# A change to a kernel

A Trainium2 kernel in raw Bass. Each change is traced through the code before it is run; then its result is given, and at the end why.

## The inputs

From the reference program:

~~~python
kernel_name = 'mk_cond_resid_d4_seqx_r4_e2dbf8'
~~~

The reference program's inputs, by name, type and shape:

~~~text
x: float32 [64, 64, 512]
itok_B_1_198: int32 [64]
itok_Bx257_0_4111: int32 [64, 257]
itok_B_37_3939: int32 [64]
itok_B_0_15: int32 [64]
itok_B_0_6: int32 [64]
L0_cond_weights: float32 [200, 64, 64]
L1_cond_Wq: float32 [512, 512]
L1_cond_Wk: float32 [256, 512]
L1_cond_Wv: float32 [256, 512]
L1_cond_Wo: float32 [512, 512]
L1_cond_q_norm_scale: float32 [64]
L1_cond_k_norm_scale: float32 [64]
L1_cond_k_blocks: float32 [4112, 4, 16, 64]
L1_cond_v_blocks: float32 [4112, 4, 16, 64]
L2_cond_W: float32 [16, 512, 512]
L2_cond_b: float32 [16, 512]
L3_cond_W: float32 [512, 512]
L3_cond_A: float32 [8, 16, 512]
L3_cond_Bm: float32 [8, 512, 16]
L3_cond_scalings: float32 [8]
~~~

## The kernel

This version passes the check below. Parts that the changes do not touch are left out, as marked.

~~~python
from contextlib import ExitStack
import concourse.bass as bass
from concourse import mybir
F32 = mybir.dt.float32
I32 = mybir.dt.int32
F32R = mybir.dt.float32r
BF16 = mybir.dt.bfloat16
ALU = mybir.AluOpType
ACT = mybir.ActivationFunctionType
AXX = mybir.AxisListType.X
NB, T, D = 64, 64, 512
PAIRS = NB // 2
P = 128
KC = D // P
H, G, HD = 8, 4, 64
GP = G // 2
BLOCK, NBLK, NPOOL = 16, 257, 4112
# ... lines 18 to 22 left out
CH = SPAN // 3
NCH = 3
WSLOTS = 5
NW = NB * WSLOTS
# ... lines 27 to 34 left out
E, NA, RANK, S0 = 16, 8, 16, 200
# ... lines 36 to 38 left out
SPLACE = NB * SLOTS // 3
# ... lines 40 to 50 left out
def at(tile, per_tile, i):
    return tile * per_tile + (i + 1)
def wait(eng, sem, value):
    if isinstance(value, int) and value <= 0:
        return
    eng.wait_ge(sem, value)
def wait_all(eng, passed, *pairs):
    for sem, value in pairs:
        wait(eng, sem, value)
    eng.sem_inc(passed, 1)
def exact_products(mm, out, pairs, start, stop):
    todo = [(l, r) for lh, ll, rh, rl in pairs for l, r in ((lh, rh), (lh, rl), (ll, rh))]
    for i, (l, r) in enumerate(todo):
        last = mm(out, l, r, start=start and i == 0, stop=stop and i == len(todo) - 1)
    return last
def build(nc, t, out):
    ctx = ExitStack()
    with ctx:
        def sb(name, shape, dt=F32):
            return ctx.enter_context(nc.sbuf_tensor(name, shape, dt))
        def sem(name):
            return ctx.enter_context(nc.semaphore(name))
        bank = [ctx.enter_context(nc.psum_tensor(f"bank{i}", [P, 512], F32)) for i in range(8)]
        x1_d = nc.dram_tensor("x1_scratch", [PAIRS, P, D], F32).ap()
        qt_d = nc.dram_tensor("qt_scratch", [PAIRS, P, D], F32).ap()
# ... lines 76 to 82 stand in the diff
        w0_v = t["w0"].rearrange("(s c) d -> s c d", c=T)
        w2_v = t["w2"].rearrange("(e p) f -> e p f", p=P)
        b2_v = t["b2"].unsqueeze(1).to_broadcast([E, T, D])
        ident = sb("ident", [P, P])
        mask = sb("mask", [P, MASKW])
        pm = sb("pm", [P, 1], I32)
        pmf = sb("pmf", [P, 1])
        idxT = sb("idxT", [CH, 2 * NCH, NB], I32)
# ... lines 91 to 97 stand in the diff
        NWL = KC * D * 2
# ... lines 99 to 107 stand in the diff
        s_const = sem("const_ready")
        s_small = sem("small_in")
# ... lines 110 to 126 left out
        s_wqh = sem("wqkv_high")
        s_wq = sem("wqkv_split")
# ... lines 129 to 134 stand in the diff
        s_ri = sem("norm_ready")
        s_xin = sem("x_in")
# ... lines 137 to 160 left out
        with pa:
            def sa(name, shape, dt=F32):
                return pa.enter_context(nc.sbuf_tensor(name, shape, dt))
            wlr = sa("wlr", [P, NWR])
            a_raw = wlr[:, NWL:NWL + KC * P]
            b_raw = wlr[:, NWL + KC * P:NWR]
# ... lines 167 to 170 left out
            X = sa("X", [P, D])
            X1 = sa("X1", [P, D])
            XTH = sa("XTH", [P, KC, P], F32R)
            XTL = sa("XTL", [P, KC, P], F32R)
# ... lines 175 to 178 left out
            KVR = sa("KVR", [P, KVW])
# ... lines 180 to 193 left out
            trig = sa("trig", [P, 5, PAIRS, HD // 2])
# ... lines 195 to 207 left out
            f257 = sa("f257", [NB, NW])
# ... lines 209 to 220 left out
            row21 = sa("row21", [NB, 1], I32)
            row5 = sa("row5", [NB, 1], I32)
            tabi21 = sa("tabi21", [NB, SLOTS], I32)
            tabi5 = sa("tabi5", [NB, WSLOTS], I32)
# ... lines 225 to 228 left out
            mr = [shared[:, i * NB * SLOTS:(i + 1) * NB * SLOTS] for i in range(WSLOTS - 1)] + [mr_last[:, :]]
            tab21 = sa("tab21", [NB, SLOTS])
# ... lines 231 to 242 stand in the diff
            def bodies(eng, body, between={}):
                cuts = sorted({1, PAIRS - 3, PAIRS - 2, PAIRS - 1, PAIRS} | set(between))
# ... lines 245 to 257 left out
            def in_turn(*parts):
                def run():
                    for part in parts:
                        part()
                return run
# ... lines 263 to 267 left out
            def _(dve):
                n = [0]
                def step(ins, name=None):
                    n[0] += 1
                    ins.then_inc(s_prep, 1)
                    if name:
                        PREP[name] = n[0]
                    dve.wait_ge(s_prep, n[0])
# ... lines 276 to 283 left out
                def angles(a, b):
# ... lines 285 to 299 left out
                    for k in range(2):
                        last = v.tensor_scalar(y[:, k], y[:, k], -3.1415925, None, ALU.max)
# ... lines 302 to 313 left out
                def indices():
# ... lines 315 to 394 left out
                    step(v.tensor_scalar(none, lw, 0.0, BIG, ALU.is_equal, ALU.mult))
                    step(v.tensor_scalar(some, lw, 0.0, BIG, ALU.is_gt, ALU.mult))
                    yield
                    step(v.scalar_tensor_tensor(idxT[:, NCH:2 * NCH, :].rearrange("p c b -> p (c b)"), lw, -1.0, none,
                                                ALU.add, ALU.add))
                    v.tensor_tensor(idxT[:, 0:NCH, :].rearrange("p c b -> p (c b)"), old, some, ALU.add
                                    ).then_inc(s_idx, 1)
                    yield
                    step(v.tensor_scalar(pns[:, :], pni[:, :], 4, 1, ALU.arith_shift_right, ALU.bitwise_and))
# ... lines 404 to 412 stand in the diff
                    dve.wait_ge(s_l0, at(q, 1, 0))
                    wait(dve, s_x1o, 16 * q)
                    wait(dve, s_xtp, q)
                    v.tensor_tensor(X1[:, :], bank[0][:, :], X[:, :], ALU.add).then_inc(s_x1, 1)
# ... lines 417 to 422 left out
                def rotated(p, a, b, q, which):
                    dst, tab = ((RT, tab1), (SW, tab2))[which - 1]
                    v.tensor_tensor(dst[:, a:b, :], QK[:, a:b, :],
                                    tab[:, q, bass.ds(p, 1), :].to_broadcast([P, b - a, HD]),
                                    ALU.mult).then_inc(s_rope, 1)
                def variance(a, b):
                    v.tensor_scalar(var[:, a:b], ss[:, a:b], 1.0 / HD, EPS, ALU.mult, ALU.add).then_inc(s_var, 1)
                def keys_then_queries(p):
# ... lines 431 to 434 left out
                    for dst, tab in (RTL, tab1), (SWL, tab2):
                        v.tensor_tensor(dst, QK[:, H:H + G, :], tab[:, 1, p:p + 1, :].to_broadcast([P, G, HD]),
                                        ALU.mult).then_inc(s_rope, 1)
                    v.tensor_reduce(ss[:, H:H + G], SQ[:, H:H + G, :], AXX, ALU.add).then_inc(s_rope, 1)
                    dve.wait_ge(s_rope, done + 3)
                    variance(H, H + G)
                    v.tensor_tensor(RTL[:, :, 0:hh], RTL[:, :, 0:hh], SWL[:, :, hh:HD], ALU.add).then_inc(s_rope, 1)
                    v.tensor_tensor(RTL[:, :, hh:HD], RTL[:, :, hh:HD], SWL[:, :, 0:hh], ALU.add).then_inc(s_rope, 1)
# ... lines 443 to 446 left out
                    v.tensor_tensor(X[:, 0:G * HD].rearrange("p (g d) -> p g d", g=G), RTL,
                                    riL[:, :].unsqueeze(2).to_broadcast([P, G, HD]), ALU.mult).then_inc(s_krl, 1)
                    dve.wait_ge(s_qe, p + 1)
                    v.tensor_reduce(ss[:, 0:H], SQ[:, 0:H, :], AXX, ALU.add).then_inc(s_rope, 1)
# ... lines 451 to 468 left out
                def body(p):
# ... lines 470 to 486 left out
                    v.tensor_scalar(var[:, :], ss[:, :], 1.0 / HD, EPS, ALU.mult, ALU.add).then_inc(s_var, 1)
# ... lines 488 to 491 left out
                def split(high, low, raw):
                    return v.tensor_tensor(low, raw, high.bitcast(F32), ALU.subtract)
                def weight_low(k):
                    dve.wait_ge(s_wqh, k + 1)
                    split(wqh[:, k, :], wql[:, k, :], wqkv[:, k, :]).then_inc(s_wq, 1)
# ... lines 497 to 514 left out
                def go_on(n_steps, of=None):
                    def run():
                        for _ in range(n_steps):
                            next(of or work)
                    return run
                def more_tables(a, b):
                    def run():
                        dve.wait_ge(s_sin, 2)
                        tables(a, b)
# ... lines 524 to 530 stand in the diff
                def scale_b():
# ... lines 532 to 540 stand in the diff
                between.update({7: more_tables(EARLY, 12), 9: more_tables(12, 16), 12: more_tables(16, 20),
# ... lines 542 to 550 stand in the diff
            def _(sp):
                sp.dma_start(cond[:, :], t["cond"].rearrange("(o b) -> o b", o=1)).then_inc(s_cond, 16)
                sp.dma_start(X[:, :], x_v[0]).then_inc(s_xin, 16)
                def blocks(q):
                    numbers = [sp.value_load(cond[0:1, bass.ds(q * 2 + half, 1)], min_val=0, max_val=S0 - 1)
                               for half in range(2)]
                    wait(sp, s_l0, q)
                    for half, number in enumerate(numbers):
                        part = slice(half * T, (half + 1) * T)
                        sp.dma_start(bd[part, part], w0_v[bass.ds(number, 1)]).then_inc(s_bd, 16)
# ... lines 561 to 563 left out
                sp.dma_start(kvb[0:T, :], t["kv2"][0, :].partition_broadcast(T)).then_inc(s_posin, 16)
                sp.dma_start(kvb[T:P, :], t["kv2"][1, :].partition_broadcast(T)).then_inc(s_posin, 16)
# ... lines 566 to 584 left out
                def body(p):
                    if has_pair(p + 2):
                        blocks(p + 2)
                    if has_pair(p + 1):
                        sp.wait_ge(s_x1, at(p + 1, 1, 0))
                        sp.dma_start(x1_d[bass.ds(p + 1, 1)], X1[:, :]).then_inc(s_x1o, 16)
                    if has_pair(p + 2):
                        sp.dma_start(X[:, :], x_v[bass.ds(p + 2, 1)]).then_inc(s_xin, 16)
                    if has_pair(p - 2) and not is_last(p - 1):
                        store_qt(p - 2)
                    if has_pair(p - 1):
# ... lines 596 to 600 left out
                        rows = X if is_last(p - 1) else KVR
                        sp.dma_start(kvd_v[bass.ds(p - 1, 1)], rows[:, :]).then_inc(s_kvo, 16)
# ... lines 603 to 614 left out
                def late_weights(*loads):
                    def run():
                        sp.wait_ge(s_lw, 3)
# ... lines 618 to 631 stand in the diff
            def _(pool):
                made = [0]
# ... lines 634 to 639 left out
                counting(pm[0:T, :], 0, 0, 1)
                counting(pm[T:P, :], 0, 0, 1)
# ... lines 642 to 707 left out
                for c in range(NCH):
                    pool.wait_ge(s_old_e[0][c], 16)
                    pool.indirect_dma_start(
                        out=KVE[:, c * KVW:(c + 1) * KVW], out_offset=None, in_=kv_d,
                        in_offset=bass.IndirectOffsetOnAxis(ap=idxs_e[:, 0, NCH + c:NCH + c + 1], axis=0),
                        bounds_check=NB * T - 1, oob_is_err=False).then_inc(s_new_e[0], 16)
            @block.scalar
            def _(act):
                def copy(dst, src):
                    return nc.scalar.activation(dst, src, ACT.Copy)
                def turned(q):
                    act.wait_ge(s_xtp, at(q, 1, 0))
                    wait(act, s_kvps, q)
                    copy(XTH[:, :, :].rearrange("p a b -> p (a b)"), bank[1][:, :]).then_inc(s_xth, 1)
                for k in range(KC):
                    act.dma_start(wqkv[:, k, :], t["wqkv"][k * P:(k + 1) * P, :]).then_inc(s_wqkv[k], 16)
                for k in range(KC):
                    act.wait_ge(s_wqkv[k], 16)
                    copy(wqh[:, k, :], wqkv[:, k, :]).then_inc(s_wqh, 1)
# ... lines 727 to 731 left out
                def late_high(i):
                    def run():
                        act.wait_ge(s_wlate, 16 * 6)
                        part = slice(i * 1024, (i + 1) * 1024)
                        copy(wlh[:, part], wlr[:, part]).then_inc(s_wlh, 1)
# ... lines 737 to 744 stand in the diff
                    bk = bank[6][:, 0:G * HD].rearrange("p (g d) -> p g d", g=G)
                    act.wait_ge(s_kvps, p + 1)
                    act.wait_ge(s_rope, 5 * p)
                    copy(QK[:, H:H + G, :], bk)
                    nc.scalar.activation(SQ[:, H:H + G, :], bk, ACT.Square).then_inc(s_kve, 1)
                    act.wait_ge(s_x1, PAIRS)
                    copy(X[:, G * HD:KVW], bank[6][:, G * HD:KVW]).then_inc(s_ve, 1)
# ... lines 752 to 762 left out
                def body(p):
                    if is_last(p):
                        return keys_then_queries(p)
                    if has_pair(p):
                        act.wait_ge(s_qps, at(p, 1, 0))
                        wait(act, s_rope, 5 * p)
# ... lines 769 to 775 left out
                    if has_pair(p - 1):
                        wait(act, s_qto, 16 * (p - 1))
                        act.wait_ge(s_qtp, at(p - 1, 1, 0))
                        copy(QT[:, :, :, :].rearrange("p b c t -> p c b t"),
                             bank[4][:, :].rearrange("p (c b t) -> p c b t", c=KC, b=2)).then_inc(s_qt, 1)
                    if has_pair(p):
                        act.wait_ge(s_var, at(p, 1, 0))
                        nc.scalar.activation(sd[:, :], var[:, :], ACT.Sqrt).then_inc(s_sd, 1)
# ... lines 784 to 790 stand in the diff
                def counts():
                    pe.wait_ge(s_prep, PREP["later"])
                    for i2 in range(WSLOTS):
                        for i in range(WSLOTS):
                            last = mm(bank[5][0:NB, i2 * BLOCK:(i2 + 1) * BLOCK],
                                      later[:, i, :].rearrange("p (b s) -> p b s", s=WSLOTS)[:, :, i2],
                                      v80b[:, i * BLOCK:(i + 1) * BLOCK], start=(i == 0), stop=(i == WSLOTS - 1))
                    last.then_inc(s_cnt, 1)
                def writers():
                    pe.wait_ge(s_prep, PREP["uc"])
                    for n in range(3):
                        for i in range(WSLOTS):
                            last = mm(bank[5 + n][0:NB, 0:SPLACE], uc[:, i, :, :].rearrange("p h u -> p (h u)"),
                                      mr[i][:, n * SPLACE:(n + 1) * SPLACE],
                                      start=(i == 0), stop=(i == WSLOTS - 1))
                        last.then_inc(s_lw, 1)
                def placed():
# ... lines 808 to 814 left out
                    for c in range(NCH):
                        last = nc.tensor.transpose(bank[6][0:CH, c * NB:(c + 1) * NB], flat_[:, c * CH:(c + 1) * CH],
                                                   ident[0:NB, 0:NB])
                    last.then_inc(s_placed, 1)
                middle = {0: lambda: l0(1), 19: counts, 21: writers, 23: placed}
                def l0(q):
                    pe.wait_ge(s_xin, at(q, 16, 15))
                    pe.wait_ge(s_bd, at(q, 32, 31))
                    wait(pe, s_x1, q)
                    mm(bank[0][:, :], bd[:, :], X[:, :], start=True, stop=True).then_inc(s_l0, 1)
                def xt(q):
                    pe.wait_ge(s_x1, at(q, 1, 0))
                    wait(pe, s_xt, q)
                    for k in range(KC):
                        last = nc.tensor.transpose(bank[1][:, k * P:(k + 1) * P], X1[:, k * P:(k + 1) * P],
# ... lines 830 to 837 left out
                def body(p):
                    if has_pair(p):
# ... lines 840 to 843 left out
                        for k in range(KC):
                            if isinstance(p, int) and p == 0:
                                pe.wait_ge(s_wq, k + 1)
                            last = exact_products(mm, bank[2][:, :], [(XTH[:, k, :], XTL[:, k, :], wqh[:, k, 0:512],
# ... lines 848 to 857 left out
                    if has_pair(p - 1):
                        pe.wait_ge(s_qr, at(p - 1, 1, 0))
                        wait(pe, s_qt, p - 1)
                        for c in range(KC):
                            last = nc.tensor.transpose(bank[4][:, c * P:(c + 1) * P],
                                                       QR[:, 2 * c:2 * c + 2, :].rearrange("p a b -> p (a b)"),
                                                       ident[:, :])
                        last.then_inc(s_qtp, 1)
# ... lines 866 to 876 left out
        with pb:
            def sbt(name, shape, dt=F32):
                return pb.enter_context(nc.sbuf_tensor(name, shape, dt))
# ... lines 880 to 892 left out
            rs = sbt("rs", [P, 8])
            rinv = sbt("rinv", [P, 8])
            W2 = [[sbt(f"W2{i}{b}", [P, KC * D]) for b in range(2)] for i in range(2)]
            XB1 = sbt("XB1", [P, D])
            XB2 = sbt("XB2", [P, D])
            XB3 = sbt("XB3", [P, D])
            BB = sbt("BB", [P, D])
            XBB = sbt("XBB", [P, D])
            XO = sbt("XO", [P, D])
# ... lines 902 to 910 stand in the diff
            s_old = s_old_e + [[sem(f"kv_old{i}_{c}") for c in range(NCH)] for i in range(2, 4)]
            s_new = s_new_e + [sem(f"kv_new{i}") for i in range(2, 4)]
# ... lines 913 to 935 left out
            s_l2 = sem("l2_done")
            s_x3 = sem("x3_ready")
# ... lines 938 to 946 stand in the diff
            s_xal = sem("xa_split")
            s_l3 = sem("l3_done")
# ... lines 949 to 958 left out
            def last_dense(p):
                return isinstance(p, int) and p == PAIRS
# ... lines 961 to 963 left out
            def _(pool):
# ... lines 965 to 969 left out
                def body(pr, attention, dense, adapted):
# ... lines 971 to 983 left out
                    def fresh(b):
                        k = 2 * pr.par + b
                        for c in range(NCH):
                            wait_all(pool, s_pass_pool, (s_old[k][c], at(pr.i, 16, 15)))
                            pool.indirect_dma_start(
                                out=KV[k][:, c, :], out_offset=None, in_=kv_d,
                                in_offset=bass.IndirectOffsetOnAxis(ap=idxs[k][:, NCH + c:NCH + c + 1], axis=0),
                                bounds_check=NB * T - 1, oob_is_err=False).then_inc(s_new[k], 16)
# ... lines 992 to 1005 left out
            def _(sp):
                def queries(pr):
                    wait(sp, s_s, 8 * (pr.n - 1))
                    sp.dma_start(QB[pr.par][:, :, :, :].rearrange("p b c t -> p (b c t)"),
                                 qt_d[bass.ds(pr.n, 1)]).then_inc(s_qin[pr.par], 16)
                def store(q):
                    sp.wait_ge(s_xo, at(q, 1, 0))
                    sp.dma_start(out_v[bass.ds(q, 1)], XO[:, :]).then_inc(s_ost, 16)
                def windows(pr):
                    for b in range(2):
                        k, n = 2 * pr.par + b, pr.n * 2 + b
                        m0 = sp.value_load(moff[0:1, bass.ds(n, 1)], min_val=0, max_val=A_MAX)
                        wait(sp, s_mx, 8 * (pr.n - 2) + 4 * (b + 1))
# ... lines 1019 to 1026 stand in the diff
                        ahead = pr.move(1 + b)
                        if not (isinstance(p, int) and ahead.n >= PAIRS):
                            for c in range(NCH):
                                wait(sp, s_old[2 * ahead.par + 1 - b][c], at(ahead.i, 16, 15))
                    def weights(b):
                        e = sp.value_load(eid[0:1, bass.ds(p * 2 + b, 1)], min_val=0, max_val=E - 1)
                        wait(sp, s_l2, p - 1)
                        landed(b)
                        sp.dma_start(W2[pr.par][b][:, :], w2_v[bass.ds(e, 1)]).then_inc(s_w2in[pr.par][b], 16)
                    def bias_rows():
                        numbers = [sp.value_load(eid[0:1, bass.ds(p * 2 + b, 1)], min_val=0, max_val=E - 1)
                                   for b in range(2)]
# ... lines 1039 to 1058 stand in the diff
                        sp.wait_ge(s_qto, 16 * PAIRS)
                    if attention and not last_pair(pr):
                        queries(pr.move(1))
                        windows(pr.move(1))
                    if attention:
                        weights(0)
# ... lines 1065 to 1073 stand in the diff
                    sp.dma_start(XB1[:, :], x1_d[bass.ds(p, 1)]).then_inc(s_x1in, 16)
                    bias_rows()
# ... lines 1076 to 1079 left out
            def _(act):
                def copy(dst, src):
                    return nc.scalar.activation(dst, src, ACT.Copy)
                def keys(pr, b, gp):
                    act.wait_ge(s_ktp, at(pr.n, 4, 2 * b + gp))
                    copy(KT[b][:, gp, :], bank[4][:, 0:SPAN]).then_inc(s_kt, 1)
                def exp(p, u):
                    act.wait_ge(s_m, at(p, 8, u))
                    wait(act, s_ptp, p * 8 + u - 1)
                    nc.scalar.activation(PR[u % 2][:, :], SM[u % 2][:, :], ACT.Exp, bias=nb[:, u:u + 1],
                                         scale=SCALE, accum_out=rs[:, u:u + 1]).then_inc(s_e, 1)
                def probs(p, u):
                    act.wait_ge(s_ptp, at(p, 8, u))
                    wait(act, s_pv, p * 8 + u - 1)
                    copy(PT[u % 2][:, :, :].rearrange("p c t -> p (c t)"),
                         bank[2 + u % 2][0:CH, 0:NCH * P]).then_inc(s_pt, 1)
                def heads(p, b):
                    act.wait_ge(s_pv, at(p, 8, 4 * b + 3))
                    wait(act, s_o, p)
                    copy(OTH[:, :, b, :], bank[5][:, 0:256].rearrange("p (c t) -> p c t", c=KC)).then_inc(s_oth, 1)
                def body(pr, attention, dense, adapted):
                    p, q, r = pr.n, pr.n - 1, pr.n - 2
# ... lines 1102 to 1107 stand in the diff
                    if attention:
                        keys(pr, 0, 1)
                        exp(p, 0)
                        exp(p, 1)
                    if dense:
# ... lines 1113 to 1119 left out
                    if dense:
                        act.wait_ge(s_x2p, at(q, 1, 0))
                        copy(XT2[:, :, :, :].rearrange("p k b t -> p (k b t)"), bank[7][:, :]).then_inc(s_xt2, 1)
# ... lines 1123 to 1138 left out
            def _(dve):
                v = nc.vector
                def low(dst, exact, high):
                    return v.tensor_tensor(dst, exact, high.bitcast(F32), ALU.subtract)
                def masked(pr, u):
# ... lines 1144 to 1149 left out
                    v.tensor_scalar(nb[:, u:u + 1], mx[:, u:u + 1], -SCALE, None, ALU.mult).then_inc(s_m, 1)
                def norm(p, j):
# ... lines 1152 to 1154 left out
                    for g2 in range(2):
                        v.tensor_scalar(PR[g2][:, :], PR[g2][:, :], rinv[:, 2 * j + g2:2 * j + g2 + 1], None,
                                        ALU.mult).then_inc(s_pn, 1)
                def heads(p, b):
                    dve.wait_ge(s_oth, at(p, 2, b))
                    low(OTL[:, :, b, :], bank[5][:, 0:256].rearrange("p (c t) -> p c t", c=KC),
                        OTH[:, :, b, :]).then_inc(s_ot, 1)
                def x3(q):
                    dve.wait_ge(s_l2, at(q, 1, 0))
                    v.tensor_tensor(XB3[:, :], bank[6][:, :], XBB[:, :], ALU.add).then_inc(s_x3, 1)
                def out_sum(r, of):
                    dve.wait_ge(s_l3, at(r, 1, 0))
# ... lines 1167 to 1172 stand in the diff
                        masked(pr, 0)
                        masked(pr, 1)
                    if adapted:
                        dve.wait_ge(s_xt3h, at(r, 1, 0))
                        low(XTL3[:, :, :].rearrange("p k t -> p (k t)"), bank[7][:, :],
                            XTH3[:, :, :].rearrange("p k t -> p (k t)")).then_inc(s_xt3, 1)
                    if attention:
                        norm(p, 0)
                    if dense:
# ... lines 1182 to 1196 stand in the diff
                    if adapted and not last_dense(p):
                        out_sum(r, 6)
                    if attention:
                        norm(p, 1)
                    if dense:
                        dve.wait_ge(s_o, at(q, 1, 0))
                        dve.wait_ge(s_x1in, at(q, 16, 15))
                        v.tensor_tensor(XB2[:, :], bank[7][:, :], XB1[:, :], ALU.add).then_inc(s_x2, 1)
# ... lines 1205 to 1209 left out
                    if dense:
                        dve.wait_ge(s_x2, at(q, 1, 0))
                        dve.wait_ge(s_bb, at(q, 32, 31))
                        wait(dve, s_x3, q)
                        v.tensor_tensor(XBB[:, :], XB2[:, :], BB[:, :], ALU.add).then_inc(s_xbb, 1)
# ... lines 1215 to 1227 left out
            def _(pe):
                mm = nc.tensor.matmul
                wo_h, wo_l, w3_h, w3_l = late(wlh, "wo"), late(wll, "wo"), late(wlh, "w3"), late(wll, "w3")
                def turn_x(tile, s_done):
                    for k in range(KC):
                        last = nc.tensor.transpose(bank[7][:, k * P:(k + 1) * P], tile[:, k * P:(k + 1) * P],
                                                   ident[:, :])
                    last.then_inc(s_done, 1)
                def keys(pr, b, gp):
# ... lines 1237 to 1240 left out
                    for c in range(NCH):
                        last = nc.tensor.transpose(bank[4][:, c * CH:(c + 1) * CH],
                                                   KV[k][:, c, gp * P:(gp + 1) * P], ident[0:CH, 0:CH])
                    last.then_inc(s_ktp, 1)
                def scores(pr, j):
# ... lines 1246 to 1250 left out
                    for g2 in range(2):
                        rows = slice(g2 * HD, (g2 + 1) * HD)
# ... lines 1253 to 1255 left out
                def turn(p, u):
                    pe.wait_ge(s_pn, at(p, 8, u))
                    wait(pe, s_pt, p * 8 + u - 1)
                    for c in range(NCH):
                        last = nc.tensor.transpose(bank[2 + u % 2][0:CH, c * P:(c + 1) * P],
                                                   PR[u % 2][:, c * CH:(c + 1) * CH], ident[:, :])
                    last.then_inc(s_ptp, 1)
                def values(pr, j):
                    p, b, gp = pr.n, j // 2, j % 2
                    pe.wait_ge(s_pt, at(p, 8, 2 * j + 1))
                    if gp == 0:
                        wait(pe, s_ot, 2 * p + b)
                    for c in range(NCH):
                        for g2 in range(2):
                            g = 2 * gp + g2
                            last = mm(bank[5][g2 * HD:(g2 + 1) * HD, gp * P:(gp + 1) * P],
                                      KV[2 * pr.par + b][:, c, (G + g) * HD:(G + g + 1) * HD], PT[g2][:, c, :],
                                      start=(c == 0), stop=(c == NCH - 1))
                            if c == NCH - 1:
                                last.then_inc(s_pv, 1)
                def output(q, a, b):
                    if a == 0:
                        pe.wait_ge(s_ot, at(q, 2, 1))
                    tok = [x[:, :, :, :].rearrange("p c b t -> p c (b t)") for x in (OTH, OTL)]
                    last = exact_products(mm, bank[7][:, :], [(tok[0][:, c, :], tok[1][:, c, :], wo_h[:, c, :],
                                                               wo_l[:, c, :]) for c in range(a, b)], a == 0, b == KC)
                    if b == KC:
                        last.then_inc(s_o, 1)
                def expert(pr, a, b):
                    if a == 0:
                        pe.wait_ge(s_xt2, at(pr.n, 1, 0))
                        wait(pe, s_xo, pr.n - 1)
                    for k in range(a, b):
                        for half in range(2):
                            if k == 0:
                                pe.wait_ge(s_w2in[pr.par][half], at(pr.i, 16, 15))
                            last = mm(bank[6][half * T:(half + 1) * T, :], XT2[:, k, half, :],
                                      W2[pr.par][half][:, k * D:(k + 1) * D], start=(k == 0), stop=(k == KC - 1),
                                      skip_group_check=True)
                    if b == KC:
# ... lines 1296 to 1312 stand in the diff
                        mm(bank[2][:, 0:P], ident[:, :], ident[:, :], start=True, stop=True)
                def last_output(before):
                    q, r = before.n, before.n - 1
                    pe.wait_ge(s_x3, at(r, 1, 0))
                    turn_x(XB3, s_x3p)
                    turn(q, 6)
                    turn(q, 7)
                    values(before, 3)
                    adapter(r, 1)
                    output(q, 0, KC)
                    dense3(0, 2, True, 0)
                    pe.wait_ge(s_x2, at(q, 1, 0))
                    turn_x(XB2, s_x2p)
                    dense3(2, KC, False, 0)
# ... lines 1327 to 1329 left out
                def dense3(a, b, start, of=6):
                    exact_products(mm, bank[of][:, :], [(*x3t[k], w3_h[:, k, :], w3_l[:, k, :]) for k in range(a, b)],
                                   start, False)
                def dense3_high(r):
                    pe.wait_ge(s_xt3h, at(r, 1, 0))
                    for k in range(KC):
                        for w in (w3_h, w3_l):
                            mm(bank[6][:, :], XTH3[:, k, :], w[:, k, :], start=k == 0 and w is w3_h, stop=False)
                def dense3_low():
                    for k in range(KC):
                        mm(bank[6][:, :], XTL3[:, k, :], w3_h[:, k, :], start=False, stop=False)
                def body(pr, attention, dense, adapted):
                    p, q, r = pr.n, pr.n - 1, pr.n - 2
                    before, more = pr.move(-1), attention and not last_pair(pr)
                    if last_dense(p):
# ... lines 1345 to 1347 left out
                    if adapted:
# ... lines 1349 to 1357 left out
                    if adapted:
                        dense3_high(r)
                        adapter(r, 7)
                    if dense:
                        values(before, 3)
                    if attention:
                        scores(pr, 1)
                        turn(p, 0)
                        turn(p, 1)
# ... lines 1367 to 1377 stand in the diff
                        scores(pr, 2)
                    if dense:
# ... lines 1380 to 1385 left out
                    if dense:
# ... lines 1387 to 1401 left out
def kernel(**inputs):
# ... lines 1403 to 1411 left out
    def rows(pool):
# ... lines 1413 to 1445 left out
~~~

## The check

Each version is built for the chip and then run in the instruction-level simulator with its race detector on. The run must end, and the outputs must be finite and agree with the reference within bounds. A version can fail by a data race, a semaphore race, a deadlock, NaN or inf, wrong values, a read of memory that it has not written, or a refusal by the build. The simulator fills memory that was never written with NaN and refuses most reads of bytes that still belong to an earlier tile. The race detector takes semaphore waits and drains, with what follows from them, as order. Queue order serves between TensorE's matmuls and transposes, except in the row-tile case below; on another engine it does not order a compute instruction's write after an earlier compute instruction's read, whatever the distance. It also counts as data races, when nothing orders them, two engines on one PSUM bank and 32-partition quadrant, reads included; two matmuls from different row tiles of one tiling mode into one bank and quadrant; and two Pool instructions in which different Q7 cores both read or both write the same 16 partitions, the cores being counted from each operand's start partition. A wait on an engine's compute instruction covers its earlier compute instructions. Most reads of SBUF or PSUM bytes last written under another tensor's name are refused, padding included.

## Change 1, to the kernel above

~~~diff
--- before.py
+++ after.py
@@ -76,7 +76,7 @@
         kv_d = nc.dram_tensor("kv_scratch", [NB * T, KVW], F32).ap()
         tab_d = nc.dram_tensor("tab_scratch", [NB, SLOTS], F32).ap()
         tabw_d = nc.dram_tensor("tabw_scratch", [NB, WSLOTS], F32).ap()
-        bs_d = nc.dram_tensor("bs_scratch", [2, NA, RANK, D], F32).ap()
+        bs_d = nc.dram_tensor("bs_scratch", [NA, 4, RANK, D], F32).ap()
         x_v = t["x"].rearrange("(n p) f -> n p f", p=P)
         kvd_v = kv_d.rearrange("(n p) f -> n p f", p=P)
         out_v = out.rearrange("(n p) f -> n p f", p=P)
@@ -91,7 +91,7 @@
         moff = sb("moff", [1, NB], I32)
         eid = sb("eid", [1, NB], I32)
         aid = sb("aid", [1, NB], I32)
-        amask = sb("amask", [2 * 2 * RANK, P])
+        sel = sb("sel", [P, 2])
         KVE = sb("KVE", [CH, 2 * NCH * KVW])
         idxs_e = sb("idxs_e", [CH, 2, 2 * NCH], I32)
         QT = sb("QT", [P, 2, KC, T])
@@ -99,9 +99,7 @@
         NWR = NWL + KC * P + D
         wlh = sb("wlh", [P, NWL], F32R)
         wll = sb("wll", [P, NWL], F32R)
-        AS = sb("AS", [P, NA * KC, 2, RANK], F32R)
-        BSH = sb("BSH", [P, D], F32R)
-        BSL = sb("BSL", [P, D], F32R)
+        AS = sb("AS", [P, NA * KC, 4, RANK])
         def late(tile, which):
             a = {"wo": 0, "w3": KC * D}[which]
             return tile[:, a:a + KC * D].rearrange("p (k n) -> p k n", k=KC)
@@ -129,6 +127,7 @@
         s_wlh = sem("late_high")
         s_wl = sem("late_split")
         s_bsc = sem("b_scaled")
+        s_bso = sem("b_stored")
         s_xth = sem("x1t_high")
         s_sum = sem("rotation_summed")
         s_rsum = sem("rotation_half")
@@ -231,12 +230,14 @@
             tab5 = sa("tab5", [NB, WSLOTS])
             flat = trig[0:NB, :, :, :].rearrange("p a b c -> p (a b c)")
             phys = flat[:, 0:SPAN].rearrange("p (m u) -> p m u", u=BLOCK)
+            BSH, BSL = (trig[:, :, :, :].rearrange("p a b c -> p (a b c)")[:, i * D:(i + 1) * D].bitcast(F32R)
+                        for i in range(2))
             none, some = (trig[0:CH, 3 + i, :, :].rearrange("p b c -> p (b c)")[:, 0:NCH * NB] for i in range(2))
             ew, twb = wlr[0:NB, 0:NW], wlr[0:NB, NW:2 * NW]
             trb = wlr[0:NB, 2 * NW:2 * NW + NB * SLOTS].rearrange("p (b s) -> p b s", s=SLOTS)
-            pni = sa("pni", [NB, 1], I32)
-            pns = sa("pns", [NB, 1], I32)
-            pnf = sa("pnf", [NB, 1])
+            pni = sa("pni", [P, 1], I32)
+            pns = sa("pns", [P, 1], I32)
+            pnf = sa("pnf", [P, 1])
             scal = sa("scal", [P, 1])
             N_SMALL = 5
             block = pa.enter_context(nc.Block())
@@ -404,9 +405,9 @@
                     yield
                     step(v.tensor_copy(pnf[:, :], pns[:, :]))
                     yield
-                    step(v.tensor_scalar(amask[:, T:P], f257[:, 0:T], 0.0, pnf[:, 0:1], ALU.mult, ALU.add))
-                    yield
-                    step(v.tensor_scalar(amask[:, 0:T], amask[:, T:P], -1.0, 1.0, ALU.mult, ALU.add))
+                    step(v.tensor_copy(sel[:, 1:2], pnf[:, 0:1]))
+                    yield
+                    step(v.tensor_scalar(sel[:, 0:1], sel[:, 1:2], -2.0, 1.0, ALU.mult, ALU.add))
                     yield
                 def first(q):
                     dve.wait_ge(s_xin, at(q, 16, 15))
@@ -524,7 +525,7 @@
                     return run
                 def late_low(i):
                     def run():
-                        dve.wait_ge(s_wlh, i + 1)
+                        dve.wait_ge(s_wlh, i + 1 + i // 2)
                         part = slice(i * 1024, (i + 1) * 1024)
                         split(wlh[:, part], wll[:, part], wlr[:, part]).then_inc(s_wl, 1)
                     return run
@@ -532,9 +533,8 @@
                     dve.wait_ge(s_wlate, 16 * 6)
                     v.tensor_scalar(b_raw, b_raw, scal[:, 0:1], None, ALU.mult).then_inc(s_bsc, 1)
                 def adapter_low():
-                    dve.wait_ge(s_wlh, 5)
-                    split(AS[:, :, 0, :], AS[:, :, 1, :], a_raw.rearrange("p (e r) -> p e r", r=RANK))
-                    split(BSH[:, :], BSL[:, :], b_raw).then_inc(s_wl, 1)
+                    dve.wait_ge(s_wlh, 3)
+                    split(BSH, BSL, b_raw).then_inc(s_wl, 1)
                 between = {p: go_on(1, rest) for p in (0, 1, 2, 4)}
                 between.update({3: lambda: tables(EARLY // 2, EARLY), 5: go_on(2, rest),
                                 6: in_turn(go_on(1, rest), go_on(5))})
@@ -542,9 +542,8 @@
                                 13: more_tables(20, 24), 14: more_tables(24, 28), 22: more_tables(28, PAIRS)})
                 between.update({8: go_on(11), 10: go_on(8), 11: go_on(1)})
                 between.update({15: go_on(4), 16: go_on(4), 17: go_on(3), 18: go_on(2), 19: go_on(2), 20: go_on(2)})
-                between.update({21: go_on(1), 23: go_on(2), 26: go_on(4)})
-                between.update({27: late_low(0), 28: in_turn(scale_b, late_low(1)), 29: late_low(2),
-                                31: in_turn(late_low(3), adapter_low)})
+                between.update({21: go_on(1), 23: go_on(2), 26: in_turn(go_on(4), scale_b)})
+                between.update({27: late_low(0), 28: late_low(1), 29: adapter_low, 30: late_low(2), 31: late_low(3)})
                 bodies(dve, body, between)
                 assert next(work, "end") == "end"
             @block.sync
@@ -618,14 +617,20 @@
                         for dst, src in loads:
                             sp.dma_start(dst, src).then_inc(s_wlate, 16)
                     return run
+                def store_b():
+                    sp.wait_ge(s_wl, 3)
+                    for g in range(4):
+                        sp.dma_start(bs_d[:, g], (BSH, BSL)[g // 2].bitcast(F32)).then_inc(s_bso, 16)
                 sp.wait_ge(s_const, N_CONST)
                 bodies(sp, body, {
+                    30: store_b,
                     12: tables_out,
                     13: tables_in,
                     23: late_weights((late(wlr, "wo"), t["woT"].rearrange("(k p) n -> p k n", p=P))),
                     24: late_weights((late(wlr, "w3"), t["w3T"].rearrange("(k p) n -> p k n", p=P))),
                     25: late_weights((a_raw, t["aT"]), (b_raw, t["bT"]))})
                 store_qt(PAIRS - 1)
+                sp.wait_ge(s_bso, 64)
                 sp.wait_ge(s_x1o, 16 * PAIRS)
                 sp.wait_ge(s_kvo, 16 * PAIRS)
             @block.gpsimd
@@ -737,8 +742,9 @@
                     return run
                 def adapter_high():
                     act.wait_ge(s_bsc, 1)
-                    copy(AS[:, :, 0, :], a_raw.rearrange("p (e r) -> p e r", r=RANK))
-                    copy(BSH[:, :], b_raw).then_inc(s_wlh, 1)
+                    copy(AS[:, :, :, :], a_raw.rearrange("p (e r) -> p e r", r=RANK).unsqueeze(2).to_broadcast(
+                        [P, NA * KC, 4, RANK]))
+                    copy(BSH, b_raw).then_inc(s_wlh, 1)
                 bq = bank[2][:, :].rearrange("p (h d) -> p h d", h=H)
                 bk = bank[3][:, 0:G * HD].rearrange("p (g d) -> p g d", g=G)
                 def keys_then_queries(p):
@@ -784,7 +790,7 @@
                         wait(act, s_kvo, 16 * p)
                         copy(KVR[:, G * HD:KVW], bank[3][:, G * HD:KVW]).then_inc(s_ve, 1)
                 bodies(act, body, {6: lambda: sines(2, EARLY, PAIRS)} |
-                       {26: in_turn(late_high(0), late_high(1)), 27: late_high(2), 28: late_high(3), 29: adapter_high})
+                       {26: in_turn(late_high(0), late_high(1)), 27: adapter_high, 28: late_high(2), 29: late_high(3)})
             @block.tensor
             def _(pe):
                 mm = nc.tensor.matmul
@@ -902,9 +908,11 @@
             XT2 = sbt("XT2", [P, KC, 2, T])
             XTH3 = sbt("XTH3", [P, KC, P], F32R)
             XTL3 = sbt("XTL3", [P, KC, P], F32R)
-            AG = sbt("AG", [P, KC * 2, 2, RANK], F32R)
+            AG = sbt("AG", [P, 2, KC * T])
             BG = sbt("BG", [P, D], F32R)
-            XAM = sbt("XAM", [2 * 2 * RANK, P])
+            XT3 = sbt("XT3", [P, KC, P])
+            XAH = sbt("XAH", [P, T], F32R)
+            XAM = sbt("XAM", [P, T])
             XA = sbt("XA", [P, P], F32R)
             s_reg = s_reg_e + [sem(f"gather_args{i}") for i in range(2, 4)]
             s_fm = [sem(f"window_mask_in{i}") for i in range(4)]
@@ -938,9 +946,9 @@
             s_x3p = sem("x3_turned")
             s_xt3h = sem("x3t_high")
             s_xt3 = sem("x3t_ready")
-            s_bso = sem("b_stored")
             s_ag = sem("a_gathered")
             s_bg = sem("b_gathered")
+            s_xt3f = sem("x3t_whole")
             s_xa = sem("xa_done")
             s_xam = sem("xa_masked")
             s_xah = sem("xa_high")
@@ -1019,8 +1027,6 @@
                         sp.dma_start(FM[k][:, :], mask[:, bass.ds(m0, SPAN)]).then_inc(s_fm[k], 16)
                 queries(Pair(0, 0))
                 windows(Pair(0, 0))
-                for h, tile in enumerate((BSH, BSL)):
-                    sp.dma_start(bs_d[h].rearrange("e r n -> (e r) n"), tile[:, :].bitcast(F32)).then_inc(s_bso, 16)
                 def body(pr, attention, dense, adapted):
                     p = pr.n
                     def landed(b):
@@ -1039,20 +1045,17 @@
                         wait(sp, s_xbb, p)
                         for b, e in enumerate(numbers):
                             sp.dma_start(BB[b * T:(b + 1) * T, :], b2_v[bass.ds(e, 1)]).then_inc(s_bb, 16)
-                    def adapters(q):
+                    def adapter_columns(q):
                         numbers = [sp.value_load(aid[0:1, bass.ds(q * 2 + b, 1)], min_val=0, max_val=NA - 1)
                                    for b in range(2)]
                         wait(sp, s_xa, q)
                         for b, e in enumerate(numbers):
-                            sp.dma_start(AG[:, :, b, :].bitcast(F32),
-                                         AS[:, :, :, :].rearrange("p (e k) h r -> p e (k h) r", e=NA)[:, bass.ds(e, 1)]
-                                         .bitcast(F32)).then_inc(s_ag, 16)
+                            sp.dma_start(AG[:, b, :], AS[:, :, :, :].rearrange("p (e k) s r -> p e (k s r)", e=NA)
+                                         [:, bass.ds(e, 1)].rearrange("p o c -> p (o c)")).then_inc(s_ag, 16)
                         wait(sp, s_l3, q)
-                        for s in range(4):
-                            for b, e in enumerate(numbers):
-                                row = 32 * s + RANK * b
-                                sp.dma_start(BG[row:row + RANK, :].bitcast(F32), bs_d[s // 3, bass.ds(e, 1)]
-                                             ).then_inc(s_bg, 16)
+                        for b, e in enumerate(numbers):
+                            sp.dma_start(BG[b * T:(b + 1) * T, :].bitcast(F32), bs_d[bass.ds(e, 1)]
+                                         .rearrange("o g r n -> (o g r) n")).then_inc(s_bg, 16)
                     if isinstance(p, int) and p == 0:
                         sp.wait_ge(s_new[1], 16 * NCH)
                     if isinstance(p, int) and p == 0:
@@ -1065,9 +1068,7 @@
                     if adapted:
                         store(p - 2)
                     if dense:
-                        if isinstance(p, int) and p == 1:
-                            sp.wait_ge(s_bso, 32)
-                        adapters(p - 1)
+                        adapter_columns(p - 1)
                     if not attention:
                         return
                     wait(sp, s_x2, p)
@@ -1102,6 +1103,7 @@
                     if adapted:
                         act.wait_ge(s_x3p, at(r, 1, 0))
                         copy(XTH3[:, :, :].rearrange("p k t -> p (k t)"), bank[7][:, :]).then_inc(s_xt3h, 1)
+                        copy(XT3[:, :, :].rearrange("p k t -> p (k t)"), bank[7][:, :]).then_inc(s_xt3f, 1)
                     if dense:
                         probs(q, 6)
                         probs(q, 7)
@@ -1167,6 +1169,8 @@
                     dve.wait_ge(s_x3, at(r, 1, 0))
                     wait(dve, s_ost, 16 * r)
                     v.tensor_tensor(XO[:, :], bank[of][:, :], XB3[:, :], ALU.add).then_inc(s_xo, 1)
+                for b in range(2):
+                    v.memset(XA[b * T:(b + 1) * T, (1 - b) * T:(2 - b) * T].bitcast(F32), 0.0)
                 def body(pr, attention, dense, adapted):
                     p, q, r = pr.n, pr.n - 1, pr.n - 2
                     if attention:
@@ -1182,15 +1186,16 @@
                         heads(q, 1)
                     if adapted:
                         dve.wait_ge(s_xa, at(r, 1, 0))
-                        two = 2 * RANK
+                        xa = bank[1 if last_dense(p) else 7][:, 0:T]
+                        v.tensor_copy(XAH[:, :], xa).then_inc(s_xah, 1)
+                        v.tensor_scalar(XAM[:, :], xa, sel[:, 1:2], None, ALU.mult).then_inc(s_xam, 1)
+                        dve.wait_ge(s_xah, at(r, 1, 0))
+                        dve.wait_ge(s_xam, at(r, 1, 0))
                         wait(dve, s_l3, r)
-                        v.tensor_tensor(XAM[:, :], bank[1 if last_dense(p) else 7][0:2 * two, 0:P], amask[:, :],
-                                        ALU.mult).then_inc(s_xam, 1)
-                        dve.wait_ge(s_xam, at(r, 1, 0))
-                        v.tensor_copy(XA[0:2 * two, :], XAM[:, :]).then_inc(s_xah, 1)
-                        v.tensor_copy(XA[3 * two:4 * two, :], XAM[0:two, :])
-                        dve.wait_ge(s_xah, at(r, 1, 0))
-                        low(XA[2 * two:3 * two, :], XAM[0:two, :], XA[0:two, :]).then_inc(s_xal, 1)
+                        for b in range(2):
+                            rows = slice(b * T, (b + 1) * T)
+                            v.scalar_tensor_tensor(XA[rows, rows], XAH[rows, :].bitcast(F32), sel[rows, 0:1],
+                                                   XAM[rows, :], ALU.mult, ALU.add).then_inc(s_xal, 1)
                     if attention:
                         masked(pr, 2)
                         masked(pr, 3)
@@ -1296,17 +1301,17 @@
                         last.then_inc(s_l2, 1)
                 x3t = [(XTH3[:, k, :], XTL3[:, k, :]) for k in range(KC)]
                 def adapter(r, of):
-                    pe.wait_ge(s_xt3, at(r, 1, 0))
+                    pe.wait_ge(s_xt3f, at(r, 1, 0))
                     pe.wait_ge(s_ag, at(r, 32, 31))
                     for k in range(KC):
-                        high_low = AG[:, 2 * k:2 * k + 2, :, :].rearrange("p h b r -> p (h b r)")
-                        for i, part in enumerate(x3t[k]):
-                            last = mm(bank[of][0:4 * RANK, 0:P], high_low, part, start=k == 0 and i == 0,
-                                      stop=k == KC - 1 and i == 1)
+                        for b in range(2):
+                            rows = slice(b * T, (b + 1) * T)
+                            last = mm(bank[of][rows, 0:T], AG[:, b, k * T:(k + 1) * T],
+                                      XT3[:, k, rows], start=k == 0, stop=k == KC - 1, skip_group_check=True)
                     last.then_inc(s_xa, 1)
                 def adapted_sum(r, of):
-                    pe.wait_ge(s_xal, at(r, 1, 0))
-                    pe.wait_ge(s_bg, at(r, 128, 127))
+                    pe.wait_ge(s_xal, at(r, 2, 1))
+                    pe.wait_ge(s_bg, at(r, 32, 31))
                     mm(bank[of][:, :], XA[:, :], BG[:, :], start=False, stop=True).then_inc(s_l3, 1)
                 def busy(n):
                     for _ in range(n):
@@ -1367,11 +1372,15 @@
                         keys(pr, 1, 0)
                     if adapted:
                         dense3_low()
+                    if dense:
+                        if adapted:
+                            pe.wait_ge(s_xah, at(r, 1, 0))
+                            pe.wait_ge(s_xam, at(r, 1, 0))
+                        output(q, 0, 2)
+                    if adapted:
                         adapted_sum(r, 6)
                     if dense:
-                        if adapted:
-                            pe.wait_ge(s_xam, at(r, 1, 0))
-                        output(q, 0, KC)
+                        output(q, 2, KC)
                     if attention:
                         values(pr, 0)
                     if attention:
~~~

### Trace

**Step 1, hunks in order.**
- `bs_d` becomes [8, 4, 16, 512] in DRAM.
- `amask` is replaced by `sel` [128, 2].
- `AS` becomes fp32 [128, 32, 4, 16], and `BSH`/`BSL` become views of `trig`.
- `s_bso` moves to the first phase, and `pni`, `pns`, `pnf` grow to 128 rows.
- `sel` is computed in `indices`.
- `late_low` and `adapter_low` get new `s_wlh` counts, and the hooks are reordered.
- `store_b` runs at SP trip 30, with a closing wait for 64.
- `adapter_high` broadcasts A four times.
- Second-phase tiles: `AG`, `XT3`, `XAH`, `XAM`; new semaphore `s_xt3f`.
- The old B store leaves the second phase, and the gathers become 2+2 DMAs per pair.
- ACT gains a second copy of bank 7, into `XT3`.
- DVE gains memsets of `XA` and a new split of the adapter product.
- PE `adapter` uses fp32 operands and waits on `s_xt3f` instead of `s_xt3`; `adapted_sum` has new counts and moves between the two halves of `output`.

**Step 2, first-phase counts.** ACT increments `s_wlh` as follows: trip 26 gives 1 and 2, trip 27 (`adapter_high`) 3, trip 28 gives 4, trip 29 gives 5. `late_low(i)` waits for `i + 1 + i // 2`, which is 1, 2, 4, 5, and `adapter_low` waits for 3. Each matches its producer. `s_wl` is then 1, 2, 3 (`adapter_low`, trip 29), 4, 5, so `sp.wait_ge(s_wl, 3)` covers both `BSH` and `BSL`. Four stores of 16 make 64, which is the final wait.

**Step 3, `trig` reuse.** The tile holds 5·32·32 = 5120 floats per partition; the views take 0:512 and 512:1024. Could a table or index step still be reading there? `more_tables(28, PAIRS)` is at DVE trip 22, and the last index steps run in `in_turn(go_on(4), scale_b)` at trip 26. ACT's write follows `act.wait_ge(s_bsc, 1)`, incremented by `scale_b`, so it is behind all that DVE work. PE's `placed` transposes run at trip 23; the DVE wait on `s_placed` is not printed. The bytes keep the name `trig`, so the owner does not change.

**Step 4, store and gather shapes.** `bs_d[:, g]` is [8, 16, 512] against a source of [128, 512]: equal element counts, different rank. What the builder does with that is not shown and decides nothing here. The gather `"o g r n -> (o g r) n"` gives [64, 512] for 64 rows of `BG`. `AG[:, b, :]` has 256 columns, and one expert of `AS` has 4·4·16 = 256. `s_bg` rises 32 per pair, matching `at(r, 32, 31)`.

**Step 5, arithmetic of the split.** Rows of `XA` are (g, r) per half. With bit 4 of the row in `sel[:, 1]`, even g gives XAH·1 + 0 and odd g gives −XAH + xa, the low part. `BG` groups 0 and 1 are high, 2 and 3 low, so all four products appear. This assumes `pni` holds the row number; its writer is left out. The off-diagonal blocks of `XA` are zeroed by the two memsets before any body.

**Step 6, new matmuls in `adapter`.** Outputs are partitions 0:64 and 64:128, 64 columns each, fp32 operands with K = 128. The halves lie in different quadrants, so each `start` clears only its own bits. The `stop` and `start` flags per half are k = 3 and k = 0.

**Step 7, who touches bank 7 around the new copy.** ACT, for adapted pair r, first at p = 2:
`copy(XTH3..., bank[7][:, :]).then_inc(s_xt3h, 1)` followed by `copy(XT3..., bank[7][:, :]).then_inc(s_xt3f, 1)`.
DVE, unchanged:
`dve.wait_ge(s_xt3h, at(r, 1, 0))`, then `low(XTL3..., bank[7][:, :], ...)`.
For r = 0 the DVE wait is for `s_xt3h` ≥ 1, met when the first ACT copy ends. The second ACT copy then reads all 128 partitions of bank 7. Does anything keep DVE's `low` off until it ends? DVE never waits on `s_xt3f`. Its earlier work in the trip is `masked(pr, 0)` and `masked(pr, 1)`, which consume the pair's first score group; the printed `scores(pr, 1)` comes after `adapter` on PE. On ACT, `keys(pr, 0, 1)`, `exp(p, 0)` and `exp(p, 1)` all follow the `XT3` copy, and `exp(p, 0)` itself waits for `s_m` from `masked(pr, 0)`. Some waits inside `masked` are unprinted, but its `SM` reuse points back to the previous pair's exponentials. No printed wait orders the two reads. The Trainium skill's PSUM page says a bank must be kept to one engine per bank and quadrant, reads against reads included, and the check counts that pair.

**Step 8, the wait removed from `adapter`.** Formerly `pe.wait_ge(s_xt3, ...)` held the write of bank 7 until DVE's `low` had read it. Now PE does `dense3_high(r)` behind `s_xt3h`, then `pe.wait_ge(s_xt3f, ...)`, `pe.wait_ge(s_ag, at(r, 32, 31))`, and writes `bank[7][rows, 0:T]`. `s_xt3f` is ACT's completion and says nothing of DVE. `s_ag` for r = 0 comes from SP's gathers, which are not gated by `s_xt3`. So is `low` ordered before the write some other way? `turn(p, 0)` waits on `s_pn`, made by `norm(p, 0)`, which follows `low` on DVE, but PE issues `turn` after `adapter`. The DVE read of bank 7 and the PE overwrite of its columns 0:64 in each 128-column block's first place are unordered: a write-after-read race on the same bytes and a bank conflict as well.

**Step 9, correction and the tail.** The overlap in Step 8 is simply columns 0:64 of the bank, inside the 512 that `low` reads; there is one output block. In the last dense trip `adapter(r, 1)` uses bank 1, so there the write misses bank 7, but every pair from p = 2 to p = 31 uses `adapter(r, 7)`.

**Step 10, remaining places.** `dense3_low` reads `XTL3` with no wait of its own; in a middle trip `turn(p, 0)` on `s_pn` already covers `low`. `output(q, 0, 2)` overwrites bank 7 after `s_xah` and `s_xam`, so after both DVE reads of the product. `XA` is rewritten behind `wait(dve, s_l3, r)`. `XAH` and `XAM` are rewritten after `out_sum` of the previous pair waited on `s_l3`, which follows `s_xal`.

**Step 11, forecast.** Two unordered pairs on bank 7 stand in each ordinary adapted trip: ACT's `XT3` read against DVE's `low`, and DVE's `low` against PE's `adapter` write. The earliest is at p = 2, before any wrong value could reach an output. Unshown builder behaviour on the store's rank is the only rival. The expected failure is a data race on PSUM bank 7.

Verdict before the run: it fails with a data race (chance of passing: 4 in 100).

### Result

The version failed with a data race.

~~~text
PsumBankConflict: PSUM bank conflict (core 0): DVE READ(bank7) and the earlier Activation READ(bank7) both use PSUM bank 7, partitions 0-31, and nothing orders them: the earlier instruction is Activation instruction #318 and engine DVE is only synchronized with Activation instructions through #317.
Prior Instruction I-4447 : ACT Activation out=[dt.float32@XT3_set:[[512, 128], [1, 512]]] in=[dt.float32@bank7_set:[[512, 128], [1, 512]], 0, 1, 0] func=ActivationFunctionType.Copy  update:S[x3t_whole]++1
Current Instruction I-5135 : DVE TensorTensor wait:S[x3t_high]>=1 out=[dt.float32r@XTL3_set:[[512, 128], [1, 512]]] in=[dt.float32@bank7_set:[[512, 128], [1, 512]], dt.float32@XTH3_set:[[512, 128], [1, 512]]] op=AluOpType.subtract  update:S[x3t_ready]++1
~~~

## Trying a fix

Step 7 found it: Activation #318, I-4447 (`x3t_whole`), reads bank 7 while DVE I-5135, waiting for `x3t_high` alone, is ordered through #317. A repair can order `low` behind I-4447 and, for Step 8, `adapter` behind `low`; that also covers `dense3` in `last_output`, which reads `XTL3`.

~~~diff
--- before.py
+++ after.py
@@ -1178,5 +1178,5 @@
                         masked(pr, 1)
                     if adapted:
-                        dve.wait_ge(s_xt3h, at(r, 1, 0))
+                        dve.wait_ge(s_xt3f, at(r, 1, 0))
                         low(XTL3[:, :, :].rearrange("p k t -> p (k t)"), bank[7][:, :],
                             XTH3[:, :, :].rearrange("p k t -> p (k t)")).then_inc(s_xt3, 1)
@@ -1302,5 +1302,5 @@
                 x3t = [(XTH3[:, k, :], XTL3[:, k, :]) for k in range(KC)]
                 def adapter(r, of):
-                    pe.wait_ge(s_xt3f, at(r, 1, 0))
+                    pe.wait_ge(s_xt3, at(r, 1, 0))
                     pe.wait_ge(s_ag, at(r, 32, 31))
                     for k in range(KC):
~~~

`s_xt3f` covers both ACT copies, so `low` starts after them; `s_xt3` then brings PE behind `low` and, through it, behind `XT3`. All three counts rise once per pair, and `low` precedes the DVE wait on `s_xa`, so no cycle appears. The remaining risk is a fault hidden behind the first one: the reuse of `XAH` in the closing trips, whose code is partly left out, or the writer of `pni`. Chance of passing: 86 in 100.

The patched version passed the check.

The pass confirms that the reported conflict is gone and that outputs agree; the version was not run on a chip. The patch cures the fault. It gives up the overlap of `low` with ACT's second copy, and of PE's `adapter` with `low`, the latter by restoring the wait that the change had replaced. No run tested the `adapter` hunk alone. The forecast's two risks were guesses at left-out lines; neither showed.

## Why change 1 failed

The rule comes from the check and the PSUM page: two engines may not use one bank and quadrant together, reads against reads included. Before the change a single ACT copy read the bank there, and DVE's wait on `s_xt3h` covered it. The change added a second ACT read of bank 7, which raises `s_xt3f`, but left `low` waiting for `s_xt3h`, so nothing orders that second read against `low`. PE's wait on `s_xt3` in `adapter` held the write of the bank until `low` had read it.

On a chip (not run) such overlapping reads raise `PSUM_COLLISION` and mostly return wrong data, by the PSUM page. The back-to-back second copy makes an overlap likely.

The trace in hindsight. The forecast was right, and Step 7 decided it.

Step 8's "in each 128-column block's first place" is false: `bank[of][rows, 0:T]` is columns 0:64 once, as Step 9 corrected.

Step 8's second fault follows from the printed code, provided that lines 1349 to 1357, left out ahead of `adapter` on PE, hold no wait that covers `low`; no run reported it. The patched version orders that pair as well.

The results settle Step 4's doubt about the store's rank: the build accepted it. Step 5's assumption on `pni` and Step 3's on the wait for `s_placed` rest on left-out lines; the patched version passed with both as they stood. Step 7's remark on `masked` and `SM` reuse was a guess.

To carry over. When a change adds a second read of a PSUM bank on one engine, check that each access by another engine to the same bank and quadrant is ordered, before or after, against both reads; a wait for the first read does not cover the second. When a wait is replaced, list which other accesses the old one held back.
